# A change to a kernel

A Trainium2 kernel in raw Bass. Each change is traced through the code before it is run; then its result is given, and at the end why.

## The inputs

The reference program's inputs, by name, type and shape:

~~~text
x: float32 [128, 128, 384]
adj: float32 [128, 128, 128]
L0_gnn_wq: float32 [384, 384]
L0_gnn_bq: float32 [384]
L0_gnn_wk: float32 [384, 384]
L0_gnn_bk: float32 [384]
L0_gnn_wv: float32 [384, 384]
L0_gnn_bv: float32 [384]
L0_gnn_wo: float32 [384, 384]
L0_gnn_bo: float32 [384]
L0_gnn_w1: float32 [384, 1536]
L0_gnn_b1: float32 [1536]
L0_gnn_w2: float32 [1536, 384]
L0_gnn_b2: float32 [384]
L0_gnn_alpha1: float32 [384]
L0_gnn_gamma1: float32 [384]
L0_gnn_alpha2: float32 [384]
L0_gnn_gamma2: float32 [384]
~~~

## The kernel

This version passes the check below.

~~~python
from contextlib import ExitStack
import concourse.bass as bass
from concourse import mybir
F32 = mybir.dt.float32
F32R = mybir.dt.float32r
ALU = mybir.AluOpType
ACT = mybir.ActivationFunctionType
AX = mybir.AxisListType
P = 128
PAIR = 2
HEADS = 8
HALF = 64
TILE = 32
HI, LO = 0, 1
PASSES = ((LO, HI), (HI, LO), (HI, HI))
RMS_EPS = 1e-6
LN_EPS = 1e-5
STAGE_SLOTS = 6
EARLY_PLACES = 13
LAG_SCORES, LAG_ATTN, LAG_FF = 1, 2, 3
def build_layer(nc, x, adj, wq, bq, wk, bk, wv, bv, wo, bo, w1, b1, w2, b2,
                alpha1, gamma1, alpha2, gamma2, out):
    graphs, nodes, d = x.shape
    f = w1.shape[1]
    rest = d // HEADS - TILE
    groups = graphs // PAIR
    toks = PAIR * nodes
    dh = d // HEADS
    kd = d // P
    hp = HEADS // 2
    fc = f // P
    scale = float(dh) ** -0.5
    slots = groups + LAG_FF
    last = groups - 1
    assert nodes == P and kd * P == d and HEADS == 8 and 2 * rest == TILE and dh <= HALF
    ctx = ExitStack()
    with ctx:
        def sb(name, shape, dt=F32):
            return ctx.enter_context(nc.sbuf_tensor(name, shape, dt))
        def ps(name, cols):
            return ctx.enter_context(nc.psum_tensor(name, [P, cols], F32))
        def sem(name):
            return ctx.enter_context(nc.semaphore(name))
        def sems(name, n):
            return [sem(f"{name}{i}") for i in range(n)]
        ctx.enter_context(nc.allow_non_contiguous_dma(reason="biases laid out by partition, once"))
        wq_s = sb("wq_s", [P, 2, kd, d], F32R)
        wk_s = sb("wk_s", [P, 2, kd, d], F32R)
        wo_s = sb("wo_s", [P, 2, kd, d], F32R)
        w1_s = sb("w1_s", [P, 2, kd, f], F32R)
        w2_s = sb("w2_s", [P, 2, fc, d], F32R)
        stage = sb("stage", [P, STAGE_SLOTS, d])
        rows = sb("rows", [P, 7, d])
        BO, BV, B2, ALPHA1, GAMMA1, ALPHA2, GAMMA2 = range(7)
        ident = sb("ident", [P, P])
        x_in = sb("x_in", [P, PAIR, d])
        x_last = sb("x_last", [P, PAIR, d])
        bias = sb("bias", [P, PAIR, P])
        Q, K = 0, 1
        qk_flat = sb("qk_flat", [P, 2, kd, toks])
        qk = sb("qk", [P, 2, hp, toks])
        v_first = sb("v_first", [P, 2, PAIR, HEADS, TILE])
        v_rest = sb("v_rest", [P, 2, PAIR, HEADS, TILE])
        probs = sb("probs", [P, PAIR, HEADS, P])
        x1 = sb("x1", [P, 2, PAIR, d])
        h_raw = sb("h_raw", [P, 2, 2 * toks])
        y = sb("y", [P, PAIR, d])
        squares = sb("squares", [P, d])
        bq_col = sb("bq_col", [P, kd])
        bk_col = sb("bk_col", [P, kd])
        b1_col = sb("b1_col", [P, fc])
        neg_half = sb("neg_half", [P, 1])
        neg_max = sb("neg_max", [P, PAIR, HEADS])
        row_sum = sb("row_sum", [P, PAIR, HEADS])
        row_inv = sb("row_inv", [P, PAIR, HEADS])
        sb("gap_a", [P, 80])
        xT = sb("xT", [P, 2, kd, toks], F32R)
        x1T = sb("x1T", [P, 2, kd, toks], F32R)
        sb("gap_b", [P, 40])
        wv_s = sb("wv_s", [P, 2, kd, d], F32R)
        sb("gap_c", [P, 8])
        ctxT = sb("ctxT", [P, PAIR, 2, kd, P], F32R)
        h = sb("h", [P, 2, fc, toks], F32R)
        sum_sq1 = sb("sum_sq1", [P, PAIR])
        sum_sq2 = sb("sum_sq2", [P, PAIR])
        mean_sq1 = sb("mean_sq1", [P, PAIR])
        mean_sq2 = sb("mean_sq2", [P, PAIR])
        inv_rms1 = sb("inv_rms1", [P, PAIR])
        inv_rms2 = sb("inv_rms2", [P, PAIR])
        stats = sb("stats", [P, PAIR, 6])
        mean_var = sb("mean_var", [P, PAIR, 2])
        var_eps = sb("var_eps", [P, PAIR])
        inv_std = sb("inv_std", [P, PAIR])
        ps_att = [ps("ps_att0", HEADS * P), ps("ps_att1", HEADS * P)]
        ps_rows = [ps("ps_rows0", 512), ps("ps_rows1", 512)]
        ps_work = [ps("ps_work0", 512), ps("ps_work1", 512)]
        stage_loaded = sems("stage_loaded", STAGE_SLOTS + EARLY_PLACES)
        weight_hi = sem("weight_hi")
        weight_split = sem("weight_split")
        cols_loaded = sem("cols_loaded")
        bv_loaded = sem("bv_loaded")
        rows_loaded = sem("rows_loaded")
        pads_zeroed = sem("pads_zeroed")
        bq_scaled = sem("bq_scaled")
        ident_zeroed = sem("ident_zeroed")
        ident_ready = sem("ident_ready")
        x_in_loaded = sem("x_in_loaded")
        x_res_loaded = sem("x_res_loaded")
        x_last_loaded = sem("x_last_loaded")
        bias_loaded = sem("bias_loaded")
        y_stored = sem("y_stored")
        xT_done = sems("xT_done", 2)
        xT_hi = sems("xT_hi", 2)
        xT_lo = sems("xT_lo", 2)
        qk_done, qk_ready = sems("qk_done", 3), sems("qk_ready", 3)
        qk_moved = sem("qk_moved")
        v_done, v_ready = sems("v_done", PAIR), sems("v_ready", PAIR)
        scores_done = sems("scores_done", PAIR)
        scores_biased = sems("scores_biased", PAIR)
        max_ready = sems("max_ready", PAIR)
        exp_ready = sems("exp_ready", PAIR)
        inv_ready = sems("inv_ready", PAIR)
        probs_ready = sems("probs_ready", PAIR)
        probsT_done = sems("probsT_done", PAIR)
        probsT_ready = sems("probsT_ready", PAIR)
        ctx_done = sems("ctx_done", PAIR)
        ctx_hi = sems("ctx_hi", PAIR)
        ctx_lo = sems("ctx_lo", PAIR)
        attn_done = sems("attn_done", PAIR)
        x_res_biased = sem("x_res_biased")
        res1_ready = sems("res1_ready", PAIR)
        sq1_ready = sems("sq1_ready", PAIR)
        ms1_ready = sems("ms1_ready", PAIR)
        rms1_ready = sems("rms1_ready", PAIR)
        x1_scaled = sems("x1_scaled", PAIR)
        x1_ready = sems("x1_ready", PAIR)
        x1_b2_ready = sem("x1_b2_ready")
        x1T_done = sems("x1T_done", 2)
        x1T_hi = sems("x1T_hi", 2)
        x1T_lo = sems("x1T_lo", 2)
        up_done = sems("up_done", fc // 2)
        silu_ready = sems("silu_ready", fc // 2)
        h_hi = sems("h_hi", fc // 2)
        h_lo = sems("h_lo", fc // 2)
        down_done = sems("down_done", PAIR)
        x_last_biased = sem("x_last_biased")
        res2_ready = sems("res2_ready", PAIR)
        sq2_ready = sems("sq2_ready", PAIR)
        ms2_ready = sems("ms2_ready", PAIR)
        rms2_ready = sems("rms2_ready", PAIR)
        y_scaled = sems("y_scaled", PAIR)
        y_summed = sems("y_summed", PAIR)
        stats_ready = sems("stats_ready", PAIR)
        var_ready = sems("var_ready", PAIR)
        var_eps_ready = sems("var_eps_ready", PAIR)
        std_ready = sems("std_ready", PAIR)
        y_ready = sems("y_ready", PAIR)
        units = []
        places = STAGE_SLOTS + EARLY_PLACES
        loads_of_place = [0] * places
        def staged_at(n):
            return n if n < places else (n - places) % STAGE_SLOTS
        probs_words = probs[:].rearrange("p b h n -> p (b h n)")
        h_words = h_raw[:].rearrange("p a n -> p (a n)")
        early_places = [probs_words[:, i * d:(i + 1) * d] for i in range(5)] + [
            y[:, 0, :], y[:, 1, :], h_words[:, 0:d], h_words[:, d:2 * d],
            x1[:, 1, 0, :], x1[:, 1, 1, :], x_last[:, 0, :], x_last[:, 1, :]]
        def staging(n):
            i = staged_at(n)
            return stage[:, i, :] if i < STAGE_SLOTS else early_places[i - STAGE_SLOTS]
        def unit(loads, parts):
            i = staged_at(len(units))
            loads_of_place[i] += len(loads)
            units.append((loads, parts[HI], parts[LO], 16 * loads_of_place[i]))
        for w_dram, w_sb in ((wq, wq_s), (wk, wk_s), (wv, wv_s)):
            for kb in range(kd):
                unit([(0, P, w_dram[kb * P:(kb + 1) * P, :])], [w_sb[:, part, kb, :] for part in (HI, LO)])
        proj_units = len(units)
        wo_rows = wo.rearrange("(h e) n -> h e n", e=dh)
        for c in range(2):
            unit([(j * TILE, TILE, wo_rows[4 * c + j, 0:TILE, :]) for j in range(4)],
                 [wo_s[:, part, c, :] for part in (HI, LO)])
        unit([(j * rest, rest, wo_rows[j, TILE:dh, :]) for j in range(HEADS)],
             [wo_s[:, part, 2, :] for part in (HI, LO)])
        out_units = len(units)
        for kb in range(kd):
            for n in range(0, f, d):
                unit([(0, P, w1[kb * P:(kb + 1) * P, n:n + d])], [w1_s[:, part, kb, n:n + d] for part in (HI, LO)])
        up_units = len(units)
        for m in range(fc):
            unit([(0, P, w2[m * P:(m + 1) * P, :])], [w2_s[:, part, m, :] for part in (HI, LO)])
        wk_from = kd
        wv_from, wo_from, w1_from, w2_from = 2 * kd, proj_units, out_units, up_units
        loads_due = {(0, 1): range(wo_from, w1_from + 4), (1, 0): range(w1_from + 4, w2_from),
                     (2, 1): range(w2_from, w2_from + 6), (3, 1): range(w2_from + 6, len(units))}
        splits_due = {(0, "queries"): range(wk_from), (0, "keys"): range(wk_from, wv_from),
                      (0, "values"): range(wv_from, wo_from), (0, "end"): range(wo_from, w1_from),
                      (1, "softmax"): range(w1_from, w1_from + 4), (2, "softmax"): range(w1_from + 4, w2_from),
                      (3, "softmax"): range(w2_from, w2_from + 4),
                      (3, 0): range(w2_from + 4, w2_from + 5), (3, 1): range(w2_from + 5, w2_from + 6),
                      (3, 2): range(w2_from + 6, w2_from + 8), (3, 3): range(w2_from + 8, w2_from + 10),
                      (3, 4): range(w2_from + 10, len(units))}
        n_cols, n_rows = 3, 6
        moves = []
        for head in range(HEADS):
            at = 0
            while at < dh:
                c, p0 = divmod(head * dh + at, P)
                n = min(dh - at, P - p0)
                moves.append((p0, c, head % 2 * HALF + at, head // 2, n))
                at += n
        def place(head):
            return head % 2 * hp + head // 2
        def live(g):
            return 0 <= g < groups
        def through(g, each=1):
            return (g + 1) * each
        x_banks = (ps_work[1][:, 0:2 * toks], ps_work[0][:, 0:toks])
        x1_banks = (ps_att[0][:, 0:2 * toks], ps_att[0][:, 2 * toks:3 * toks])
        def run_slots(slot):
            for t in range(slots + 1):
                slot(t)
        def group_rows(ap, g):
            return ap[g * PAIR:(g + 1) * PAIR].rearrange("b n e -> n b e")
        block = ctx.enter_context(nc.Block())
        @block.sync
        def _(sp):
            def load_x(g):
                if live(g - 1 - LAG_ATTN):
                    for b in range(PAIR):
                        sp.wait_ge(res1_ready[b], through(g - 1 - LAG_ATTN))
                elif live(g - 1):
                    for i in range(2):
                        sp.wait_ge(xT_done[i], through(g - 1))
                sp.dma_start(x_in[:], group_rows(x, g)).then_inc(x_in_loaded, 16)
            def load_residual(g):
                if live(g + LAG_ATTN):
                    for i in range(2):
                        sp.wait_ge(xT_done[i], through(g + LAG_ATTN))
                else:
                    for b in range(PAIR):
                        sp.wait_ge(res1_ready[b], through(g - 1))
                sp.dma_start(x_in[:], group_rows(x, g)).then_inc(x_res_loaded, 16)
            def load_weights(n):
                i = staged_at(n)
                if n >= places + STAGE_SLOTS:
                    sp.wait_ge(weight_split, n - STAGE_SLOTS + 1)
                elif n >= places:
                    sp.wait_ge(weight_split, i + 1)
                for p0, rows_n, src in units[n][0]:
                    sp.dma_start(staging(n)[p0:p0 + rows_n, :], src).then_inc(stage_loaded[i], 16)
            load_x(0)
            for n in range(wk_from, wo_from):
                load_weights(n)
            sp.dma_start(rows[:, BV, :], bv.partition_broadcast(P)).then_inc(bv_loaded, 16)
            def slot_program(t):
                g_attn, g_ff, g_out = t - LAG_ATTN, t - LAG_FF, t - LAG_FF - 1
                if live(g_attn):
                    load_residual(g_attn)
                elif live(t + 1):
                    load_x(t + 1)
                if t == 1:
                    for i, row in ((BO, bo), (ALPHA1, alpha1), (GAMMA1, gamma1), (B2, b2), (ALPHA2, alpha2),
                                   (GAMMA2, gamma2)):
                        sp.dma_start(rows[:, i, :], row.partition_broadcast(P)).then_inc(rows_loaded, 16)
                for n in loads_due.get((t, 0), ()):
                    load_weights(n)
                if live(t):
                    if live(t - 1):
                        sp.wait_ge(scores_biased[PAIR - 1], through(t - 1))
                    sp.dma_start(bias[:], group_rows(adj, t)).then_inc(bias_loaded, 16)
                for n in loads_due.get((t, 1), ()) if t == 0 else ():
                    load_weights(n)
                if live(g_attn) and live(t + 1):
                    load_x(t + 1)
                if live(g_ff):
                    for b in range(PAIR):
                        if live(g_ff - 1):
                            sp.wait_ge(y_summed[b], through(g_ff - 1))
                    if t == LAG_FF:
                        sp.wait_ge(weight_split, places)
                    sp.dma_start(x_last[:], group_rows(x, g_ff)).then_inc(x_last_loaded, 16)
                if live(t):
                    if live(t - 1):
                        sp.wait_ge(scores_done[PAIR - 1], through(t - 1))
                    for i in range(3):
                        sp.wait_ge(qk_ready[i], through(t))
                    for p0, c, to, pair, n in moves if t > 0 else moves[:len(moves) // 2]:
                        sp.dma_start(qk[to:to + n, :, pair, :], qk_flat[p0:p0 + n, :, c, :]).then_inc(qk_moved, 16)
                if live(g_out) and g_out < last:
                    for b in range(PAIR):
                        sp.wait_ge(y_ready[b], through(g_out))
                    sp.dma_start(group_rows(out, g_out), y[:]).then_inc(y_stored, 16)
                elif live(g_out):
                    for b in range(PAIR):
                        sp.wait_ge(y_ready[b], through(g_out))
                        sp.dma_start(out[g_out * PAIR + b], y[:, b, :]).then_inc(y_stored, 16)
                for n in loads_due.get((t, 1), ()) if t > 0 else ():
                    load_weights(n)
            run_slots(slot_program)
            sp.wait_ge(y_stored, 16 * (groups - 1 + PAIR))
        @block.gpsimd
        def _(pool):
            pool.memset(v_rest[:], 0.0)
            pool.memset(neg_half[:], -0.5).then_inc(pads_zeroed, 1)
            pool.memset(ident[:], 0.0).then_inc(ident_zeroed, 1)
            pool.wait_ge(ident_zeroed, 1)
            pool.affine_select(out=ident[:], in_=ident[:], compare_op=ALU.not_equal, fill=1.0, base=0,
                               pattern=[[-1, P]], channel_multiplier=1).then_inc(ident_ready, 1)
            pool.wait_ge(rows_loaded, 16 * n_rows)
            pool.wait_ge(pads_zeroed, 1)
            def row(i):
                return rows[:, i, :].unsqueeze(1).to_broadcast([P, PAIR, d])
            def inverse_root(b, source, s_source, g, times, eps, shifted, s_shifted, result, s_result):
                pool.wait_ge(s_source[b], through(g))
                pool.tensor_scalar(shifted[:, b:b + 1], source, times, eps, ALU.mult,
                                   ALU.add).then_inc(s_shifted[b], 1)
                pool.wait_ge(s_shifted[b], through(g))
                pool.tensor_tensor(result[:, b:b + 1], shifted[:, b:b + 1], neg_half[:],
                                   ALU.pow).then_inc(s_result[b], 1)
            def rms1_root(g, b):
                inverse_root(b, sum_sq1[:, b:b + 1], sq1_ready, g, 1.0 / d, RMS_EPS,
                             mean_sq1, ms1_ready, inv_rms1, rms1_ready)
            def rms2_root(g, b):
                inverse_root(b, sum_sq2[:, b:b + 1], sq2_ready, g, 1.0 / d, RMS_EPS,
                             mean_sq2, ms2_ready, inv_rms2, rms2_ready)
            def std_root(g, b):
                inverse_root(b, mean_var[:, b, 1:2], var_ready, g, 1.0, LN_EPS,
                             var_eps, var_eps_ready, inv_std, std_ready)
            def slot_program(t):
                g_attn, g_ff, g_out = t - LAG_ATTN, t - LAG_FF, t - LAG_FF - 1
                if live(g_attn):
                    pool.wait_ge(x_res_loaded, through(g_attn, 16))
                    pool.tensor_tensor(x_in[:], x_in[:], row(BO), ALU.add).then_inc(x_res_biased, 1)
                if live(g_out):
                    rms2_root(g_out, 1)
                if live(g_attn):
                    for b in range(PAIR):
                        rms1_root(g_attn, b)
                if live(g_out):
                    std_root(g_out, 1)
                if live(g_ff):
                    pool.wait_ge(h_lo[fc // 2 - 1], through(g_ff))
                    for i in range(2):
                        pool.wait_ge(x1T_done[i], through(g_ff))
                    pool.tensor_tensor(x1[:, g_ff % 2], x1[:, g_ff % 2], row(B2),
                                       ALU.add).then_inc(x1_b2_ready, 1)
                    pool.wait_ge(x_last_loaded, through(g_ff, 16))
                    pool.tensor_tensor(x_last[:], x_last[:], row(GAMMA2),
                                       ALU.add).then_inc(x_last_biased, 1)
                    rms2_root(g_ff, 0)
                    std_root(g_ff, 0)
            run_slots(slot_program)
        @block.tensor
        def _(pe):
            def passes(ps_out, pairs):
                n = len(PASSES) * len(pairs)
                i = 0
                for stationary, moving in pairs:
                    for sta, mov in PASSES:
                        mm = pe.matmul(ps_out, stationary(sta), moving(mov), start=(i == 0), stop=(i == n - 1))
                        i += 1
                return mm
            def transpose_rows(ps_out, rows_in, blocks, done):
                for i, kb in enumerate(blocks):
                    for b in range(PAIR):
                        at = i * toks + b * P
                        mm = pe.transpose(ps_out[:, at:at + P], rows_in[:, b, kb * P:(kb + 1) * P], ident[:])
                mm.then_inc(done, 1)
            def transpose_x(g):
                pe.wait_ge(x_in_loaded, through(g, 16))
                for i, blocks in enumerate(((0, 1), (2,))):
                    if live(g - LAG_FF - 1):
                        pe.wait_ge(silu_ready[fc // 2 - 2 + i], through(g - LAG_FF - 1))
                    elif live(g - 1):
                        pe.wait_ge(v_ready[i], through(g - 1))
                    transpose_rows(x_banks[i], x_in, blocks, xT_done[i])
            def transpose_probs(g, b):
                pe.wait_ge(probs_ready[b], through(g, 2))
                if b == 0 and g == last:
                    for i in range(2):
                        pe.wait_ge(x1T_lo[i], through(g - 1))
                for head in range(HEADS):
                    mm = pe.transpose(ps_att[b][:, head * P:(head + 1) * P], probs[:, b, head, :], ident[:])
                mm.then_inc(probsT_done[b], 1)
            def transpose_x1(g):
                for b in range(PAIR):
                    pe.wait_ge(x1_ready[b], through(g))
                if g == last - 1:
                    pe.wait_ge(scores_biased[0], through(last))
                else:
                    pe.wait_ge(probsT_ready[0], through(min(g + 1, last)))
                for i, blocks in enumerate(((0, 1), (2,))):
                    transpose_rows(x1_banks[i], x1[:, g % 2], blocks, x1T_done[i])
            def context(g, b):
                pe.wait_ge(probsT_ready[b], through(g))
                pe.wait_ge(v_ready[b], through(g))
                if live(g + LAG_ATTN):
                    pe.wait_ge(xT_lo[1 - b], through(g + LAG_ATTN))
                else:
                    pe.wait_ge(silu_ready[fc // 2 - 1 - b], through(g + LAG_ATTN - LAG_FF - 1))
                for side in range(2):
                    for pair in range(hp):
                        head = 2 * pair + side
                        pe.matmul(ps_work[b][pair * TILE:(pair + 1) * TILE, 2 * P:3 * P], v_rest[:, g % 2, b, head, :],
                                  probs[:, b, place(head), :], start=(side == 0), stop=(side == 1))
                for head in range(HEADS):
                    p0, at = head % 4 * TILE, head // 4 * P
                    mm = pe.matmul(ps_work[b][p0:p0 + TILE, at:at + P], v_first[:, g % 2, b, head, :],
                                   probs[:, b, place(head), :], start=True, stop=True)
                mm.then_inc(ctx_done[b], 1)
            def scores(g, b):
                if b == 0:
                    pe.wait_ge(qk_moved, through(g, 16 * len(moves)))
                if live(g - 1):
                    pe.wait_ge(probsT_ready[b], through(g - 1))
                if b == 0 and live(g + LAG_SCORES - LAG_FF):
                    for i in range(2):
                        pe.wait_ge(x1T_lo[i], through(g + LAG_SCORES - LAG_FF))
                for head in range(HEADS):
                    c, p0 = head // 2, head % 2 * HALF
                    at = place(head) * P
                    mm = pe.matmul(ps_att[b][:, at:at + P],
                                   qk[p0:p0 + dh, Q, c, b * P:(b + 1) * P],
                                   qk[p0:p0 + dh, K, c, b * P:(b + 1) * P],
                                   start=True, stop=True)
                mm.then_inc(scores_done[b], 1)
            def output_product(g, b):
                if live(g + LAG_ATTN - LAG_FF - 1):
                    pe.wait_ge(res2_ready[b], through(g + LAG_ATTN - LAG_FF - 1))
                pe.wait_ge(ctx_lo[b], through(g))
                passes(ps_rows[b][:, 0:d], [
                    (lambda part, c=c: ctxT[:, b, part, c, :], lambda part, c=c: wo_s[:, part, c, :])
                    for c in range(kd)]).then_inc(attn_done[b], 1)
            def project_qk(g):
                for i in range(2):
                    pe.wait_ge(xT_lo[i], through(g))
                for n, blocks in enumerate((((wq_s, 0), (wq_s, 1)), ((wq_s, 2), (wk_s, 0)),
                                            ((wk_s, 1), (wk_s, 2)))):
                    if g == 0 and n < 2:
                        pe.wait_ge(weight_split, (n + 1) * kd)
                    if n == 2:
                        pe.wait_ge(qk_ready[0], through(g))
                    for j, (w, c) in enumerate(blocks):
                        mm = passes(ps_work[n % 2][:, j * toks:(j + 1) * toks], [
                            (lambda part, kb=kb: w[:, part, kb, c * P:(c + 1) * P],
                             lambda part, kb=kb: xT[:, part, kb, :]) for kb in range(kd)])
                    mm.then_inc(qk_done[n], 1)
            def project_v(g, b):
                if g == 0 and b == 0:
                    pe.wait_ge(weight_split, proj_units)
                pe.wait_ge(qk_ready[b + 1], through(g))
                passes(ps_work[1 - b][:, 0:d], [
                    (lambda part, kb=kb: xT[:, part, kb, b * P:(b + 1) * P],
                     lambda part, kb=kb: wv_s[:, part, kb, :]) for kb in range(kd)]).then_inc(v_done[b], 1)
            def up(g):
                for i in range(2):
                    pe.wait_ge(x1T_lo[i], through(g))
                for m in range(fc // 2):
                    if m >= 2:
                        pe.wait_ge(silu_ready[m - 2], through(g))
                    elif live(g + LAG_FF):
                        pe.wait_ge(v_ready[m], through(g + LAG_FF))
                    elif g == last:
                        pe.wait_ge(silu_ready[fc // 2 - 2 + m], through(g - 1))
                    for j in range(2):
                        mm = passes(ps_work[(m + 1) % 2][:, j * toks:(j + 1) * toks], [
                            (lambda part, kb=kb: w1_s[:, part, kb, (2 * m + j) * P:(2 * m + j + 1) * P],
                             lambda part, kb=kb: x1T[:, part, kb, :]) for kb in range(kd)])
                    mm.then_inc(up_done[m], 1)
            def down(g, b):
                if live(g + LAG_FF - LAG_ATTN):
                    pe.wait_ge(res1_ready[b], through(g + LAG_FF - LAG_ATTN))
                elif live(g - 1):
                    pe.wait_ge(res2_ready[b], through(g - 1))
                for m in range(fc):
                    if b == 0 and m % 2 == 0:
                        pe.wait_ge(h_lo[m // 2], through(g))
                    if b == 0 and g == 0:
                        pe.wait_ge(weight_split, up_units + m + 1)
                    for i, (sta, mov) in enumerate(PASSES):
                        mm = pe.matmul(ps_rows[b][:, 0:d], h[:, sta, m, b * P:(b + 1) * P], w2_s[:, mov, m, :],
                                       start=(m == 0 and i == 0), stop=(m == fc - 1 and i == len(PASSES) - 1))
                mm.then_inc(down_done[b], 1)
            def slot_program(t):
                g_scores, g_attn, g_ff = t - LAG_SCORES, t - LAG_ATTN, t - LAG_FF
                if t == 0:
                    transpose_x(0)
                if g_attn == last:
                    for b in range(PAIR):
                        transpose_probs(last, b)
                if live(g_attn):
                    for b in range(PAIR):
                        context(g_attn, b)
                if live(g_scores):
                    for b in range(PAIR):
                        scores(g_scores, b)
                if live(g_attn):
                    if g_attn == 0:
                        pe.wait_ge(weight_split, out_units)
                    for b in range(PAIR):
                        output_product(g_attn, b)
                if live(t):
                    project_qk(t)
                    for b in range(PAIR):
                        project_v(t, b)
                if live(g_ff):
                    if g_ff == 0:
                        pe.wait_ge(weight_split, up_units)
                    up(g_ff)
                elif live(t + 1):
                    transpose_x(t + 1)
                if live(g_scores) and g_scores < last:
                    for b in range(PAIR):
                        transpose_probs(g_scores, b)
                if live(g_ff) and live(t + 1):
                    transpose_x(t + 1)
                if live(g_attn):
                    transpose_x1(g_attn)
                if live(g_ff):
                    for b in range(PAIR):
                        down(g_ff, b)
            pe.wait_ge(ident_ready, 1)
            pe.wait_ge(pads_zeroed, 1)
            run_slots(slot_program)
        @block.scalar
        def _(act):
            def weights_hi(t, point):
                for n in splits_due.get((t, point), ()):
                    _, hi, _, loaded = units[n]
                    act.wait_ge(stage_loaded[staged_at(n)], loaded)
                    act.activation(hi, staging(n), ACT.Copy).then_inc(weight_hi, 1)
            for n in range(wk_from):
                act.dma_start(staging(n), units[n][0][0][2]).then_inc(stage_loaded[staged_at(n)], 16)
            for col, src in ((bq_col, bq), (bk_col, bk), (b1_col, b1)):
                act.dma_start(col[:], src.rearrange("(c p) -> p c", p=P)).then_inc(cols_loaded, 16)
            def transposed_hi(g, i, ps_in, done, xT_out, ready):
                blocks = 2 - i
                act.wait_ge(done[i], through(g))
                act.activation(xT_out[:, HI, 2 * i:2 * i + blocks, :].rearrange("p c n -> p (c n)"),
                               ps_in[:, 0:blocks * toks], ACT.Copy).then_inc(ready[i], 1)
            def probsT_out(g, b):
                act.wait_ge(probsT_done[b], through(g))
                act.activation(probs[:, b].rearrange("p h n -> p (h n)"), ps_att[b][:],
                               ACT.Copy).then_inc(probsT_ready[b], 1)
            def context_hi(g, b):
                act.wait_ge(ctx_done[b], through(g))
                act.activation(ctxT[:, b, HI].rearrange("p c n -> p (c n)"), ps_work[b][:, 0:d],
                               ACT.Copy).then_inc(ctx_hi[b], 1)
            def exponentials(g, b):
                act.wait_ge(max_ready[b], through(g))
                for head in range(HEADS):
                    e = act.activation(probs[:, b, head, :], probs[:, b, head, :], ACT.Exp,
                                       bias=neg_max[:, b, head:head + 1], accum_out=row_sum[:, b, head:head + 1])
                    if head % hp == hp - 1:
                        e.then_inc(exp_ready[b], 1)
            def squares_after(done, g):
                if live(g):
                    act.wait_ge(done, through(g))
            def attention_squares(g, b):
                act.wait_ge(res1_ready[b], through(g))
                if b == 1:
                    squares_after(sq1_ready[0], g)
                elif live(g + LAG_ATTN - LAG_FF - 1):
                    squares_after(sq2_ready[1], g + LAG_ATTN - LAG_FF - 1)
                else:
                    squares_after(sq1_ready[1], g - 1)
                act.activation(squares[:], x1[:, g % 2, b, :], ACT.Square,
                               accum_out=sum_sq1[:, b:b + 1]).then_inc(sq1_ready[b], 1)
            def output_squares(g, b):
                act.wait_ge(res2_ready[b], through(g))
                if b == 1:
                    squares_after(sq2_ready[0], g)
                elif live(g + LAG_FF - LAG_ATTN):
                    squares_after(sq1_ready[1], g + LAG_FF - LAG_ATTN)
                else:
                    squares_after(sq2_ready[1], g - 1)
                act.activation(squares[:], y[:, b, :], ACT.Square,
                               accum_out=sum_sq2[:, b:b + 1]).then_inc(sq2_ready[b], 1)
            def queries_out(g, n):
                act.wait_ge(qk_done[n], through(g))
                if n == 0 and live(g - 1):
                    act.wait_ge(qk_moved, through(g - 1, 16 * len(moves)))
                for j, c in enumerate(((0, 1), (2,))[n]):
                    e = act.activation(qk_flat[:, Q, c, :], ps_work[n][:, j * toks:(j + 1) * toks], ACT.Identity,
                                       bias=bq_col[:, c:c + 1], scale=scale)
                if n == 1:
                    e = act.activation(qk_flat[:, K, 0, :], ps_work[1][:, toks:2 * toks], ACT.Identity,
                                       bias=bk_col[:, 0:1])
                e.then_inc(qk_ready[n], 1)
            def silu(g):
                for m in range(fc // 2):
                    act.wait_ge(up_done[m], through(g))
                    if m >= 2:
                        act.wait_ge(h_lo[m - 2], through(g))
                    elif live(g - 1):
                        act.wait_ge(h_lo[fc // 2 - 2 + m], through(g - 1))
                    for j in range(2):
                        e = act.activation(h_raw[:, m % 2, j * toks:(j + 1) * toks],
                                           ps_work[(m + 1) % 2][:, j * toks:(j + 1) * toks], ACT.Silu,
                                           bias=b1_col[:, 2 * m + j:2 * m + j + 1])
                    e.then_inc(silu_ready[m], 1)
                    weights_hi(g + LAG_FF, m)
            def slot_program(t):
                g_scores, g_attn, g_ff, g_out = t - LAG_SCORES, t - LAG_ATTN, t - LAG_FF, t - LAG_FF - 1
                def x_out():
                    for i in range(2):
                        transposed_hi(t + 1, i, x_banks[i], xT_done, xT, xT_hi)
                if t == 0:
                    weights_hi(t, "queries")
                    for i in range(2):
                        transposed_hi(0, i, x_banks[i], xT_done, xT, xT_hi)
                    weights_hi(t, "keys")
                    weights_hi(t, "values")
                if g_attn == last:
                    for b in range(PAIR):
                        probsT_out(last, b)
                if live(g_out):
                    output_squares(g_out, 1)
                if live(g_attn):
                    for b in range(PAIR):
                        context_hi(g_attn, b)
                weights_hi(t, "softmax")
                if t == 0:
                    act.wait_ge(cols_loaded, 16 * n_cols)
                    act.wait_ge(bq_scaled, 1)
                if t <= 1:
                    queries_out(t, 0)
                if live(g_scores):
                    exponentials(g_scores, 0)
                if live(g_attn):
                    attention_squares(g_attn, 0)
                if live(t) and t > 1:
                    queries_out(t, 0)
                if live(g_attn):
                    attention_squares(g_attn, 1)
                if live(t):
                    queries_out(t, 1)
                if live(g_scores) and g_scores < last:
                    exponentials(g_scores, 1)
                if t == 0:
                    for i in range(3):
                        act.wait_ge(qk_ready[i], through(t))
                    for p0, c, to, pair, n in moves[len(moves) // 2:]:
                        act.dma_start(qk[to:to + n, :, pair, :], qk_flat[p0:p0 + n, :, c, :]).then_inc(qk_moved, 16)
                if live(g_ff):
                    act.preload_act_table(ACT.Silu)
                    if g_ff == 0:
                        act.wait_ge(weight_split, places)
                    silu(g_ff)
                elif live(t + 1):
                    x_out()
                weights_hi(t, "end")
                if live(g_scores) and g_scores < last:
                    for b in range(PAIR):
                        probsT_out(g_scores, b)
                if live(g_ff) and live(t + 1):
                    x_out()
                if live(g_attn):
                    for i in range(2):
                        transposed_hi(g_attn, i, x1_banks[i], x1T_done, x1T, x1T_hi)
                if live(g_ff):
                    if live(g_scores + 1) or g_scores == last:
                        act.preload_act_table(ACT.Exp)
                    if g_scores == last:
                        exponentials(last, 1)
                    output_squares(g_ff, 0)
            run_slots(slot_program)
        @block.vector
        def _(dve):
            dve.wait_ge(pads_zeroed, 1)
            def scale_query_bias():
                dve.wait_ge(cols_loaded, 16 * n_cols)
                dve.tensor_scalar(bq_col[:], bq_col[:], scale, None, ALU.mult).then_inc(bq_scaled, 1)
            def weights_lo(t, point):
                for n in splits_due.get((t, point), ()):
                    _, hi, lo, _ = units[n]
                    dve.wait_ge(weight_hi, n + 1)
                    dve.tensor_tensor(lo, staging(n), hi.bitcast(F32),
                                      ALU.subtract).then_inc(weight_split, 1)
            def transposed_lo(g, i, ps_in, hi_ready, xT_out, ready):
                blocks = 2 - i
                dve.wait_ge(hi_ready[i], through(g))
                part = [xT_out[:, p, 2 * i:2 * i + blocks, :].rearrange("p c n -> p (c n)") for p in (HI, LO)]
                dve.tensor_tensor(part[LO], ps_in[:, 0:blocks * toks], part[HI].bitcast(F32),
                                  ALU.subtract).then_inc(ready[i], 1)
            def context_lo(g, b):
                dve.wait_ge(ctx_hi[b], through(g))
                dve.tensor_tensor(ctxT[:, b, LO].rearrange("p c n -> p (c n)"), ps_work[b][:, 0:d],
                                  ctxT[:, b, HI].rearrange("p c n -> p (c n)").bitcast(F32),
                                  ALU.subtract).then_inc(ctx_lo[b], 1)
            def bias_and_max(g, b):
                dve.wait_ge(scores_done[b], through(g))
                if b == 0:
                    dve.wait_ge(bias_loaded, through(g, 16))
                dve.tensor_tensor(probs[:, b], ps_att[b][:].rearrange("p (h n) -> p h n", n=P),
                                  bias[:, b, :].unsqueeze(1).to_broadcast([P, HEADS, P]),
                                  ALU.add).then_inc(scores_biased[b], 1)
                dve.wait_ge(scores_biased[b], through(g))
                dve.tensor_reduce(neg_max[:, b, :], probs[:, b], AX.X, ALU.max,
                                  negate=True).then_inc(max_ready[b], 1)
            def normalise(g, b, half):
                heads = slice(half * hp, (half + 1) * hp)
                dve.wait_ge(exp_ready[b], through(g, 2) - 1 + half)
                dve.reciprocal(row_inv[:, b, heads], row_sum[:, b, heads]).then_inc(inv_ready[b], 1)
                dve.wait_ge(inv_ready[b], through(g, 2) - 1 + half)
                dve.tensor_tensor(probs[:, b, heads], probs[:, b, heads],
                                  row_inv[:, b, heads].unsqueeze(2).to_broadcast([P, hp, P]),
                                  ALU.mult).then_inc(probs_ready[b], 1)
            def keys_out(g):
                dve.wait_ge(qk_done[2], through(g))
                if live(g - 1):
                    dve.wait_ge(qk_moved, through(g - 1, 16 * len(moves)))
                for c in (1, 2):
                    e = dve.tensor_scalar(qk_flat[:, K, c, :], ps_work[0][:, (c - 1) * toks:c * toks],
                                          bk_col[:, c:c + 1], None, ALU.add)
                e.then_inc(qk_ready[2], 1)
            def values_out(g, b):
                if g == 0 and b == 0:
                    dve.wait_ge(bv_loaded, 16)
                dve.wait_ge(v_done[b], through(g))
                if live(g - 2):
                    dve.wait_ge(ctx_done[b], through(g - 2))
                by_head = ps_work[1 - b][:, 0:d].rearrange("p (h e) -> p h e", e=dh)
                bias_by_head = rows[:, BV, :].rearrange("p (h e) -> p h e", e=dh)
                dve.tensor_tensor(v_first[:, g % 2, b], by_head[:, :, 0:TILE], bias_by_head[:, :, 0:TILE], ALU.add)
                for side in range(2):
                    e = dve.tensor_tensor(
                        v_rest[:, g % 2, b, side:HEADS:2, side * rest:(side + 1) * rest],
                        by_head[:, side:HEADS:2, TILE:dh], bias_by_head[:, side:HEADS:2, TILE:dh], ALU.add)
                e.then_inc(v_ready[b], 1)
            def residual1(g, b):
                if b == 0:
                    dve.wait_ge(x_res_biased, through(g))
                dve.wait_ge(attn_done[b], through(g))
                dve.tensor_tensor(x1[:, g % 2, b, :], ps_rows[b][:, 0:d], x_in[:, b, :],
                                  ALU.add).then_inc(res1_ready[b], 1)
            def norm1(g, b):
                dve.wait_ge(rms1_ready[b], through(g))
                dve.scalar_tensor_tensor(out=x1[:, g % 2, b, :], in0=x1[:, g % 2, b, :],
                                         scalar=inv_rms1[:, b:b + 1], in1=rows[:, ALPHA1, :],
                                         op0=ALU.mult, op1=ALU.mult).then_inc(x1_scaled[b], 1)
                dve.wait_ge(x1_scaled[b], through(g))
                dve.tensor_tensor(x1[:, g % 2, b, :], x1[:, g % 2, b, :], rows[:, GAMMA1, :],
                                  ALU.add).then_inc(x1_ready[b], 1)
            def split_h(g, m):
                hi = h[:, HI, 2 * m:2 * m + 2, :].rearrange("p c n -> p (c n)")
                dve.wait_ge(silu_ready[m], through(g))
                dve.tensor_copy(hi, h_raw[:, m % 2, :]).then_inc(h_hi[m], 1)
                dve.wait_ge(h_hi[m], through(g))
                dve.tensor_tensor(h[:, LO, 2 * m:2 * m + 2, :].rearrange("p c n -> p (c n)"), h_raw[:, m % 2, :],
                                  hi.bitcast(F32), ALU.subtract).then_inc(h_lo[m], 1)
            def residual2(g, b):
                if b == 0:
                    dve.wait_ge(x1_b2_ready, through(g))
                    if live(g - 1):
                        dve.wait_ge(y_stored, through(g - 1, 16))
                dve.wait_ge(down_done[b], through(g))
                dve.tensor_tensor(y[:, b, :], ps_rows[b][:, 0:d], x1[:, g % 2, b, :],
                                  ALU.add).then_inc(res2_ready[b], 1)
            def norm2_and_stats(g, b):
                dve.wait_ge(rms2_ready[b], through(g))
                dve.scalar_tensor_tensor(out=y[:, b, :], in0=y[:, b, :], scalar=inv_rms2[:, b:b + 1],
                                         in1=rows[:, ALPHA2, :], op0=ALU.mult,
                                         op1=ALU.mult).then_inc(y_scaled[b], 1)
                dve.wait_ge(y_scaled[b], through(g))
                if b == 0:
                    dve.wait_ge(x_last_biased, through(g))
                dve.tensor_tensor(y[:, b, :], y[:, b, :], x_last[:, b, :], ALU.add).then_inc(y_summed[b], 1)
                dve.wait_ge(y_summed[b], through(g))
                dve.bn_stats(stats[:, b, :], y[:, b, :]).then_inc(stats_ready[b], 1)
                dve.wait_ge(stats_ready[b], through(g))
                dve.bn_aggr(mean_var[:, b, :], stats[:, b, :]).then_inc(var_ready[b], 1)
            def layer_norm(g, b):
                dve.wait_ge(std_ready[b], through(g))
                dve.tensor_scalar(y[:, b, :], y[:, b, :], mean_var[:, b, 0:1], inv_std[:, b:b + 1],
                                  ALU.subtract, ALU.mult).then_inc(y_ready[b], 1)
            def slot_program(t):
                g_scores, g_attn, g_ff, g_out = t - LAG_SCORES, t - LAG_ATTN, t - LAG_FF, t - LAG_FF - 1
                if live(g_out):
                    residual2(g_out, 1)
                if t == 0:
                    weights_lo(t, "queries")
                    for i in range(2):
                        transposed_lo(0, i, x_banks[i], xT_hi, xT, xT_lo)
                    weights_lo(t, "keys")
                    scale_query_bias()
                    weights_lo(t, "values")
                if live(g_attn):
                    for b in range(PAIR):
                        context_lo(g_attn, b)
                    if g_attn == 0:
                        dve.wait_ge(rows_loaded, 16 * n_rows)
                if live(g_scores):
                    bias_and_max(g_scores, 0)
                if live(g_attn):
                    residual1(g_attn, 0)
                if live(g_scores):
                    bias_and_max(g_scores, 1)
                if live(g_attn):
                    residual1(g_attn, 1)
                weights_lo(t, "softmax")
                if live(g_out):
                    if g_out < last:
                        layer_norm(g_out, 0)
                    norm2_and_stats(g_out, 1)
                if live(g_attn):
                    norm1(g_attn, 0)
                if live(t):
                    keys_out(t)
                if live(g_scores):
                    normalise(g_scores, 0, 0)
                if live(t):
                    values_out(t, 0)
                if live(g_scores):
                    normalise(g_scores, 0, 1)
                if live(t):
                    values_out(t, 1)
                if live(g_out):
                    layer_norm(g_out, 1)
                if live(g_attn):
                    norm1(g_attn, 1)
                if live(g_scores) and g_scores < last:
                    for half in range(2):
                        normalise(g_scores, 1, half)
                if live(g_ff):
                    for m in range(fc // 2):
                        split_h(g_ff, m)
                        weights_lo(t, m)
                if live(t + 1):
                    for i in range(2):
                        transposed_lo(t + 1, i, x_banks[i], xT_hi, xT, xT_lo)
                weights_lo(t, "end")
                if live(g_attn):
                    for i in range(2):
                        transposed_lo(g_attn, i, x1_banks[i], x1T_hi, x1T, x1T_lo)
                if g_scores == last:
                    for half in range(2):
                        normalise(last, 1, half)
                if live(g_ff):
                    residual2(g_ff, 0)
                    norm2_and_stats(g_ff, 0)
                    if g_ff == last:
                        layer_norm(g_ff, 0)
            run_slots(slot_program)
_INS = ["x", "adj"] + ["L0_gnn_" + n for n in (
    "wq", "bq", "wk", "bk", "wv", "bv", "wo", "bo", "w1", "b1", "w2", "b2",
    "alpha1", "gamma1", "alpha2", "gamma2")]
def kernel(**inputs):
    import numpy as _np
    import concourse.bacc as _bacc
    from concourse import mybir as _mybir
    from concourse.bass_utils import run_bass_kernel_spmd as _run
    nc = _bacc.Bacc("TRN2", target_bir_lowering=False, num_devices=1, dynamic_dma_scratch_size=1024)
    arrays, args = {}, []
    for name in _INS:
        a = _np.ascontiguousarray(inputs[name])
        arrays[f"in_{name}"] = a
        args.append(nc.dram_tensor(f"in_{name}", a.shape, _mybir.dt.from_np(a.dtype), kind="ExternalInput").ap())
    args.append(nc.dram_tensor("out", inputs["x"].shape, F32, kind="ExternalOutput").ap())
    build_layer(nc, *args)
    r = _run(nc, [arrays], core_ids=[0])
    return r.results[0]["out"]
~~~

## The check

Each version is built for the chip and then run in the instruction-level simulator with its race detector on. The run must end, and the outputs must be finite and agree with the reference within bounds. A version can fail by a data race, a semaphore race, a deadlock, NaN or inf, wrong values, a read of memory that it has not written, or a refusal by the build. The simulator fills memory that was never written with NaN and refuses most reads of bytes that still belong to an earlier tile. The race detector takes semaphore waits and drains, with what follows from them, as order. Queue order serves between TensorE's matmuls and transposes, except in the row-tile case below; on another engine it does not order a compute instruction's write after an earlier compute instruction's read, whatever the distance. It also counts as data races, when nothing orders them, two engines on one PSUM bank and 32-partition quadrant, reads included; two matmuls from different row tiles of one tiling mode into one bank and quadrant; and two Pool instructions in which different Q7 cores both read or both write the same 16 partitions, the cores being counted from each operand's start partition. A wait on an engine's compute instruction covers its earlier compute instructions. Most reads of SBUF or PSUM bytes last written under another tensor's name are refused, padding included.

## Change 1, to the kernel above

~~~diff
--- before.py
+++ after.py
@@ -361,6 +361,8 @@
                         mm = pe.matmul(ps_out, stationary(sta), moving(mov), start=(i == 0), stop=(i == n - 1))
                         i += 1
                 return mm
+            def short_product(ps_out):
+                pe.matmul(ps_out, wo_s[:, HI, 0, 0:8], wo_s[:, HI, 0, 0:8], start=True, stop=True)
             def transpose_rows(ps_out, rows_in, blocks, done):
                 for i, kb in enumerate(blocks):
                     for b in range(PAIR):
@@ -428,6 +430,8 @@
             def output_product(g, b):
                 if live(g + LAG_ATTN - LAG_FF - 1):
                     pe.wait_ge(res2_ready[b], through(g + LAG_ATTN - LAG_FF - 1))
+                if b == 0:
+                    short_product(ps_rows[1][0:8, 384:392])
                 pe.wait_ge(ctx_lo[b], through(g))
                 passes(ps_rows[b][:, 0:d], [
                     (lambda part, c=c: ctxT[:, b, part, c, :], lambda part, c=c: wo_s[:, part, c, :])
@@ -473,6 +477,8 @@
                     pe.wait_ge(res1_ready[b], through(g + LAG_FF - LAG_ATTN))
                 elif live(g - 1):
                     pe.wait_ge(res2_ready[b], through(g - 1))
+                if b == 0:
+                    short_product(ps_rows[1][0:8, 384:392])
                 for m in range(fc):
                     if b == 0 and m % 2 == 0:
                         pe.wait_ge(h_lo[m // 2], through(g))
~~~

### Trace

1. The diff, hunk by hunk.
- Hunk 1 adds `short_product(ps_out)`: one TensorE matmul, both operands `wo_s[:, HI, 0, 0:8]` (SBUF, float32r, 128 × 8), `start=True, stop=True`, no semaphore increment.
- Hunk 2 calls it in `output_product` for `b == 0`, onto `ps_rows[1][0:8, 384:392]`, after the `res2_ready[0]` wait and before the `ctx_lo[0]` wait.
- Hunk 3 calls it in `down` for `b == 0`, same target, after the `res1_ready[0]` or `res2_ready[0]` wait.

2. Shapes and legality. `2 * rest == TILE` gives rest = 16, dh = 48, d = 384, kd = 3. `ps_rows[1]` is [128, 512] fp32, one 2 KiB bank. Columns 384..391 lie inside it, past the `0:d` range. The output is 8 × 8 from partition 0, fp32 in PSUM, quadrant 0. K = 128, so it uses the whole row range. The operands are SBUF float32r, as in `passes`. For an 8-column float32r matmul the Trainium skill does not say that it is refused.

3. Is `wo_s[:, HI, 0, 0:8]` written first? Units 9 to 11 (`wo_from` = 9, `out_units` = 12) write `wo_s`. The first call is `output_product(0, 0)` at t = 2, behind `pe.wait_ge(weight_split, out_units)`. `weights_lo` increments `weight_split` after waiting on `weight_hi`, so the ScalarE write of the HI part is ordered before the read. `wo_s` is never rewritten.

4. Written-bits. `start=True` clears the bits of the bank on the quadrants written. Is a group open in `ps_rows[1]`? In `output_product(g, 0)` and `down(g, 0)` the group that follows targets `ps_rows[0]`. The groups on `ps_rows[1]` open later with their own `start` and close before the next short product. The Trainium skill, "PSUM — Partial Sum Buffer", states that matmuls start and complete in program order and that only bits are cleared, not data. Values in `0:d` survive, and nothing reads columns 384..391.

5. Other engines on this bank. VectorE reads `ps_rows[b][:, 0:d]` in `residual1` and `residual2`, on all 128 partitions, so quadrant 0 is included. The same page says that disjoint columns of one bank and quadrant still collide. The question is whether each short product is ordered against `residual1(·, 1)` and `residual2(·, 1)`.

6. Hunk 2, first trips. At t = 2 (g = 0) nothing has read `ps_rows[1]`. The later read `residual1(0, 1)` waits on `attn_done[1]`, raised by later matmuls, which covers the short product. At t = 3 (g = 1) the previous reader is `residual1(0, 1)`. TensorE has passed `x1_ready[1] >= 1` in `transpose_x1(0)`, and `norm1(0, 1)` comes after it on VectorE. Ordered.

7. Hunk 2, middle trip. At t = 4, g = 2: `g + LAG_ATTN - LAG_FF - 1` = 0, so the wait is `res2_ready[0] >= 1`, raised by `residual2(0, 0)` at the end of VectorE's slot 3. The reader of `ps_rows[1]` is `residual2(0, 1)`, first in VectorE's slot 4, which that wait does not cover. Do earlier TensorE waits in slot 4 cover it?
- `context(2, b)` waits on `probsT_ready` (ScalarE slot 3), `v_ready` (slot 2) and `xT_lo >= 5` (VectorE slot 3).
- `scores(3, b)` waits on `qk_moved` (from `qk_ready` of slot 3), `probsT_ready`, and `x1T_lo >= 2` (VectorE slot 3).
None of these follows `residual2(0, 1)`. The wait that would cover it is `ctx_lo[0] >= 3`, since `context_lo` comes after `residual2(g_out, 1)` on VectorE, but the short product is placed above that line. The write to quadrant 0 of the bank is unordered with the VectorE read. This needs groups ≥ 3 and recurs in every later slot with `g_attn` and `g_out` live. The graph count is 128 (`x` is [128, 128, 384]), so groups = 64. If group 4 or 3 is not live, the substitute waits are slot-3 events as well.

8. Hunk 3. At t = 3, `down(0, 0)` waits on `res1_ready[0] >= 2`, which alone misses `residual1(1, 1)`. But `transpose_x1(1)` precedes it and waits on `x1_ready[1] >= 2`, which covers both that read and the slot's `residual2(g_out, 1)`. Middle slots close the same way. In the last slot, g = last, `g_attn` = last + 2 is dead, so there is no `transpose_x1`, and the wait is `res2_ready[0]` for last − 1. `up(last)` for m ≥ 2 waits on `silu_ready[m - 2]`. For `silu` m = 2, ScalarE waits on `h_lo[0]` of this slot, which follows `residual2(last − 1, 1)` on VectorE. More directly, `silu(last)` follows `output_squares(g_out, 1)` on ScalarE, which waited on `res2_ready[1]`. This chain orders the read before the short product.

9. Semaphores. No increment or wait is added or moved, so the counts stand and no cycle arises.

10. Weighing. The operand is written, values are untouched and hunk 3 is ordered. Hunk 2 at t = 4 leaves a TensorE write and the VectorE read in `residual2(0, 1)` unordered on one bank and quadrant, whatever the schedule. A build refusal of the 8-column float32r matmul is only a possibility. The run should stop on a PSUM bank conflict.

Verdict before the run: it fails with a data race (chance of passing: 6 in 100).

### Result

The version failed with a data race.

~~~text
PsumBankConflict: PSUM bank conflict (core 0): PE WRITE(ps_rows1) and the earlier DVE READ(ps_rows1) both use PSUM bank 5, partitions 0-31, and nothing orders them: the earlier instruction is DVE instruction #153 and engine PE is only synchronized with DVE instructions through #148.
Prior Instruction I-34505 : DVE TensorTensor wait:S[down_done1]>=1 out=[dt.float32@y_set+384:[[768, 128], [1, 384]]] in=[dt.float32@ps_rows1_set:[[512, 128], [1, 384]], dt.float32@x1_set+384:[[1536, 128], [1, 384]]] op=AluOpType.add  update:S[res2_ready1]++1
Current Instruction I-4841 :  PE Matmult wait:S[res2_ready0]>=1 out=[dt.float32@ps_rows1_set+384:[[512, 8], [1, 8]]] in=[dt.float32r@wo_s_set:[[2304, 128], [1, 8]], dt.float32r@wo_s_set:[[2304, 128], [1, 8]]] start_tensor_calc=True stop_tensor_calc=True tile_size=(128, 32) tile_position=(0, 0) 
~~~

## Trying a fix

Step 7 found it: the `PE WRITE(ps_rows1)` is the short product of `output_product(2, 0)`, held only by `res2_ready0>=1`. The `DVE READ` #153 is `residual2(0, 1)`, waiting on `down_done1>=1`, while PE is synchronized only through #148. A repair can order that read first; a wait on `res2_ready[1]` does so and keeps the product ahead of `ctx_lo[0]`.

~~~diff
--- before.py
+++ after.py
@@ -432,4 +432,6 @@
                     pe.wait_ge(res2_ready[b], through(g + LAG_ATTN - LAG_FF - 1))
                 if b == 0:
+                    if live(g + LAG_ATTN - LAG_FF - 1):
+                        pe.wait_ge(res2_ready[1], through(g + LAG_ATTN - LAG_FF - 1))
                     short_product(ps_rows[1][0:8, 384:392])
                 pe.wait_ge(ctx_lo[b], through(g))
~~~

The added wait covers `residual2(g - 2, 1)` and VectorE's earlier reads of `ps_rows[1]`. Its producer needs only `down_done[1]` from the previous TensorE slot and precedes `context_lo`, on which TensorE waits next anyway, so no cycle arises. The count equals the one already used for `b == 1`. Hunk 3 stays ordered through `x1_ready[1]` or, in the last slot, the `silu_ready` chain. A conflict hidden in that last slot is the small remaining risk. Chance of passing: 94 in 100.

The patched version passed the check.

The pass confirms the added wait with the rest of change 1 kept; the patched version was not run on a chip. It cures the fault by ordering the read before the write. It gives up the short product's overlap with `residual2(g - 2, 1)`. The forecast's "needs only `down_done[1]`" is false beyond that instruction's own wait: the producer also stands behind VectorE's slot before it in queue. The calls in `down` passed unchanged.

## Why change 1 failed

The deciding rule is in the Trainium skill, "PSUM — Partial Sum Buffer": two engines on one bank and quadrant collide even at disjoint columns. Before the change, the write to `ps_rows[1]` in `output_product(g, 1)` was protected by its own `res2_ready[1]` wait.

A chip is exposed too (not run): if the two accesses overlap, that page gives a `PSUM_COLLISION` error and mostly wrong data for the reader.

The trace in hindsight. Step 7 decided it. Step 8 has one false number: `down(last, 0)` runs at t = last + 3, where `g_attn` is last + 1, not last + 2. That group is dead too, so the argument of the step stands. Step 7 rested on the graph count (`x` is [128, 128, 384], so groups = 64); the failing matmul's wait, which in `output_product` is the one of g = 2, together with the cure by a patch in that function alone, agrees that group 2 is live. The last sentence of step 7 is false where group 3 is not live: `probsT_ready[b]` then comes from `probsT_out(last, b)` in ScalarE's slot 4. That instruction stands ahead of `output_squares(0, 1)`, so its wait does not cover `residual2(0, 1)` either. The doubt of steps 2 and 10 about the 8-column float32r matmul is settled for the build and the simulator. The failing run stopped at t = 4 and so reached only the call in `down` at t = 3. The patched version ran to the end with every call in `down` as the change wrote it, and no conflict was reported, which agrees with step 8.

To carry over. When a matmul is added onto spare columns of a PSUM bank in a quadrant that another engine reads or writes, list those accesses per slot and check that each is ordered before or after the new matmul, directly or through a chain of waits. A wait on an engine's compute instruction covers that instruction and its earlier compute instructions: `res2_ready[0]` does not cover `residual2(g - 2, 1)`, which VectorE issues later.
